# A change to a kernel

A Trainium2 kernel in raw Bass. Each change is traced through the code before it is run; then its result is given, and at the end why.

## The inputs

The reference program's inputs, by name, type and shape:

~~~text
x: float32 [6250, 256]
src: int32 [100000]
dst: int32 [100000]
edge_weight: float32 [100000]
L0_mix_W_qk: float32 [2, 256, 256]
L0_mix_b_qk: float32 [2, 256]
L0_mix_W_v: float32 [256, 256]
L0_mix_b_v: float32 [256]
L0_mix_gamma: float32 [256]
L0_mix_beta: float32 [256]
L0_ffn_gamma: float32 [256]
L0_ffn_beta: float32 [256]
L0_ffn_Wr: float32 [256, 8]
L0_ffn_br: float32 [8]
L0_ffn_W1: float32 [8, 256, 512]
L0_ffn_b1: float32 [8, 512]
L0_ffn_W2: float32 [8, 512, 256]
L0_ffn_b2: float32 [8, 256]
~~~

## The kernel

This version passes the check below. Parts that the changes do not touch are left out, as marked.

~~~python
from contextlib import ExitStack
import concourse.bass as bass
from concourse import mybir
F32 = mybir.dt.float32
BF16 = mybir.dt.bfloat16
I32 = mybir.dt.int32
U32 = mybir.dt.uint32
ALU = mybir.AluOpType
ACT = mybir.ActivationFunctionType
AX_X = mybir.AxisListType.X
P = 128
PI = 3.141592653589793
# ... lines 13 to 16 left out
def gnn_layer(nc, x, src, dst, edge_weight, W_qk, b_qk, W_v, b_v, bn_gamma, bn_beta,
              gamma, beta, Wr, br, W1, b1, W2, b2, out):
    N, D = x.shape
    NE = src.shape[0]
    NX, _, H = W1.shape
    KB = D // P
# ... lines 23 to 34 left out
    G = 3
# ... lines 36 to 54 left out
    LEVELS = 6
    NEWT = 2 * LEVELS
# ... lines 57 to 65 left out
    DC = D + 2 * NX + 2
    AVG = D + 2 * NX
# ... lines 68 to 73 left out
    with ctx:
# ... lines 75 to 134 left out
        chunk = Carve(R1)
        turned_rows = chunk(KB, G * P)
        assert chunk.at <= early_rows.at
        chunk.at = early_rows.at
# ... lines 139 to 146 left out
        last16 = chunk(G, dt=BF16)
# ... lines 148 to 155 left out
        Wc = chunk(G, P)
        Jt = chunk(G, P)
        chunk.at += (4 - G) * 14 * P
        at_both = chunk.at
        Both = chunk(G, D)
        chunk.at = at_both + 4 * D
        Bmat = chunk(G, D)
        Rt = chunk(G, D, dt=BF16)
        STm = chunk(G, D)
        GT = chunk(G, KB * P)
# ... lines 166 to 172 stand in the diff
        events_r = found_at(RC, BK * REC)
        events_h = found_at(HC, BK * HREC)
# ... lines 175 to 178 left out
        found_at.at = at_pick
        past_h, mask_h, picked_h = found_at(HC, BK + 1), found_at(HC, BK), found_at(HC, HREC, BK)
        assert found_at.at <= at_both
        found_at.at = at_pick
# ... lines 183 to 185 left out
        found_at.at = at_both
# ... lines 187 to 189 left out
        w_lo, w_hi, t_of, t_at, not_t, rank, is_pair, second, valid, ahead_by, span, same, both_in, factor_of, cos_of, sin_of, sign_of, less_of = [found_at(NCH) for _ in range(18)]
# ... lines 191 to 193 left out
        wk, wv, Pacc, wq, wqT, bn = [soft(KB, D) for _ in range(6)]
        bvB = soft(D)
        addrow = Pacc.rearrange("p k d -> p (k d)")[:, 0:DC]
        addhi = Pacc.rearrange("p k d -> p (k d)")[:, DC:DC + DC // 2].bitcast(BF16)
        turned0 = soft(KB, D)
# ... lines 199 to 210 left out
        before = tabled(CK * P)
# ... lines 212 to 241 left out
        ident = sb("ident", [P, P])
# ... lines 243 to 245 left out
        ones = sb("ones", [P, P])
# ... lines 247 to 273 left out
        flush = sb("flush", [P, 2, KB])
        calm = sb("calm", [P, 2, KB])
        seen = sb("seen", [P, 2, G])
        found = sb("found", [P, G])
        Mrot = sb("Mrot", [P, KB, D])
        comb = sb("comb", [P, KB, DC])
        small = sb("small", [P, 16])
        unread = sb("unread", [P, 8])
        bq_c = sb("bq_c", [P, KB])
# ... lines 283 to 286 left out
        bet_c = sb("bet_c", [P, KB])
        wr_s = sb("wr_s", [P, KB, NX])
        wrg = sb("wrg", [P, KB, NX])
        add_c = sb("add_c", [P, KB])
        stdv = sb("stdv", [P, NT])
        brB = sb("brB", [P, NX])
        b1c = sb("b1c", [P, NX, H // P])
        addparts = sb("addparts", [96, DC], BF16)
# ... lines 295 to 303 left out
        n_groups_i = sb("n_groups_i", [1, 1], I32)
# ... lines 305 to 346 left out
        bank = [twin_banks[i // 2][:, 512 * (i % 2):512 * (i % 2) + 512] for i in range(8)]
# ... lines 348 to 351 left out
        TB, apV, misc = bank[4], bank[5], bank[7]
        apM = [bank[6][:, 0:D], bank[5][:, D:2 * D]]
        S = {}
        for n in ("const consts tables edges keys_loaded bias_k wload xld0a xld0b xld1 xld2 xld3 xld4 xld5 xld_tail sines dve act pool pe ends_in "
                  "xn_ready xT_psum xT_done keys_psum ebias_ready exp_done exT_psum exT_done "
                  "mix_psum mix_acc LT_psum o1_psum W_done o2_psum Y_done Jt_own Lleft_own V_psum V_done M_psum M_done "
                  "blk_seen rows_in pos_seen recs_in found_own flds_own flds_ready taken Ot_ready scaled_rows TB_psum marks_ready Lready B_ready GT_psum GT_done Rt_ready ST_ready Y_ready D_psum D_done "
                  "incl_out ends_out angles_done rstd_ready ngroups combT_ok comb_pe comb_dve setup_own wrg_ok x2_psum x2_done "
                  "std_need squared std_done scl_ready z_ready msk_ready rank_psum slot_ready "
# ... lines 361 to 367 stand in the diff
            return nc.Fori(lo, hi, engines=bass.OrderedEngineSet([eng.engine]), head_slot={eng.engine: 0})
        def chain(eng, s):
# ... lines 370 to 379 left out
        def settle(eng):
            eng.sem_inc(S["dve_settled"] if eng is nc.vector else S["pool_settled"], 1)
        def parts_of(v):
            return v[0:EVEN], v[EVEN:EP]
        def bcast_row(ap, n):
            return ap.rearrange("(a n) -> a n", a=1).broadcast_to([P, n])
# ... lines 386 to 391 left out
        HIST, BASES, PAIR_SUMS, TURNED, ROW, BACK, TURNED_BACK, OVERS, U_A, U_B, SWAPPED = range(1, 12)
        ROWS_OF, FULL_ROWS, HISTORY, SCALES, FLUSHED = range(1, 6)
# ... lines 394 to 400 stand in the diff
            return HK if g < HG else RK
        def cells_of(g):
# ... lines 403 to 410 left out
        def cells_view(span):
            g0, g1, _ = span
# ... lines 413 to 450 left out
        def _(sp):
# ... lines 452 to 464 left out
            for dstt, s in ((hi_raw.bitcast(I32), src), (hj_raw.bitcast(I32), dst), (h_theta, edge_weight)):
                sp.dma_start(dstt, s[0:HP * HL].rearrange("(p l) -> p l", p=HP)).then_inc(S["edges_h"], 16)
# ... lines 467 to 473 left out
            sp.dma_start(wr_s[:, :, :], Wr.rearrange("(k p) e -> p k e", p=P)).then_inc(S["wload"], 16)
# ... lines 475 to 482 left out
            sp.dma_start(erec_d[NE:NE + 2 * P, :].rearrange("(p l) r -> p (l r)", l=2), padrec[:, :]).then_inc(S["erec_out"], 16)
            sp.dma_start(hrec_d[HP * HL:HP * HL + BK, :].rearrange("(o l) r -> o (l r)", o=1), zrow[0:1, 0:BK * HREC]).then_inc(S["hrec_out"], 16)
            sp.wait_ge(S["sines"], 4)
            for into, out_of in zip(parts_of(erec_d[0:NE, :].rearrange("(p l) r -> p (l r)", p=EP)), parts_of(erec.rearrange("p l r -> p (l r)"))):
                sp.dma_start(into, out_of).then_inc(S["erec_out"], 16)
            sp.wait_ge(S["edge_dve"], HEADED)
            sp.wait_ge(S["edge_pool"], HEADS)
            sp.dma_start(hrec_d[0:HP * HL, :].rearrange("(p l) r -> p (l r)", p=HP), hrec.rearrange("p l r -> p (l r)")).then_inc(S["hrec_out"], 16)
            sp.dma_start(incl_d[NB:NB + 1, :], zrow[0:1, 0:BL]).then_inc(S["incl_out"], 16)
            sp.wait_ge(S["edge_pool"], NUMBERS_OUT)
# ... lines 493 to 497 left out
            sp.dma_start(ends, ends_d.rearrange("a b -> (a b)").rearrange("(o n) -> o n", o=1).broadcast_to([P, NB])).then_inc(S["ends_in"], 16)
# ... lines 499 to 502 left out
            sp.wait_ge(S["erec_out"], 48)
            sp.wait_ge(S["hrec_out"], 32)
# ... lines 505 to 556 left out
        def _(pool):
# ... lines 558 to 635 left out
            pool.sem_inc(S["edge_pool"], 1)
# ... lines 637 to 640 left out
            pool.sem_inc(S["edge_pool"], 1)
# ... lines 642 to 644 left out
            pool.sem_inc(S["edge_pool"], 1)
            link(TSp(hrec[:, :, 0], h_incl, sums4[0:HP, 1:2], 1.0, ALU.add, ALU.mult))
            pool.sem_inc(S["edge_pool"], 1)
# ... lines 648 to 658 left out
            def gather_recs(k):
                pool.wait_ge(S["idx_set"], k + 2)
                settle(pool)
                for g in range(G):
                    nc.gpsimd.indirect_dma_start(
                        out=recs[:, g, :], out_offset=None, in_=erec_d,
                        in_offset=bass.IndirectOffsetOnAxis(ap=idx[:, 1, g:g + 1], axis=0)).then_inc(S["recs_in"], 16)
            def gather_pairs():
# ... lines 667 to 671 left out
                TSp(idx[:, 1, :], found[:, :], 0.5, None, ALU.mult).then_inc(S["idx_set"], 1)
                gather_recs(0)
            def gather_steps(k):
                pool.wait_ge(S["flds_own"], k * PERF)
                settle(pool)
                TSp(idx[:, 1, :], rawpos[:, :], float(NE), None, ALU.min).then_inc(S["idx_set"], 1)
                gather_recs(k)
# ... lines 679 to 683 left out
            def gather_head():
                for c in range(HC):
                    nc.gpsimd.indirect_dma_start(
                        out=events_h[:, c, :], out_offset=None, in_=hrec_d.rearrange("(b l) r -> b (l r)", l=BK),
                        in_offset=bass.IndirectOffsetOnAxis(ap=block_of[:, c:c + 1], axis=0)).then_inc(S["ev3"], 16)
            def fields(k):
# ... lines 690 to 695 left out
                pool.wait_ge(S["recs_in"], k * (16 * G) + 16 * G)
# ... lines 697 to 740 left out
            pool.wait_ge(S["erec_out"], 48)
# ... lines 742 to 746 left out
            pool.wait_ge(S["hrec_out"], 32)
# ... lines 748 to 751 left out
            pool.sem_inc(S["edge_pool"], 1)
# ... lines 753 to 758 left out
            pool.sem_inc(S["edge_pool"], 1)
# ... lines 760 to 764 left out
            gather_steps(1)
            fields(1)
# ... lines 767 to 772 left out
            nc.gpsimd.tensor_scalar(ident2, ident[:, :], 2.0, None, ALU.mult)
            nc.gpsimd.memset(STm[:, :, :], 0.0).then_inc(S["empty_group"], 1)
# ... lines 775 to 786 stand in the diff
            for i in range(3):
                part = addparts[32 * i:32 * i + 1, :]
                pl(nc.gpsimd.tensor_copy(addhi, addrow))
                pl(nc.gpsimd.tensor_copy(part, addhi[32 * i:32 * i + 1, :]))
# ... lines 791 to 796 stand in the diff
                    out=send_d, out_offset=bass.IndirectOffsetOnAxis(ap=slot_all[0:r, t, c:c + 1], axis=0),
                    in_=row_all[0:r, t, :], in_offset=None).then_inc(S["next_sent" if c else "top_sent"], 16)
# ... lines 799 to 803 left out
            def send_back(i, b, into):
                pool.wait_ge(S["y_done"], i + 3)
                settle(pool)
# ... lines 807 to 854 left out
        def _(act):
            eps, eps_sq = small[:, 0:1], small[:, 12:13]
            act.wait_ge(S["consts"], 1)
            def deviations(i):
                act.wait_ge(S["xstats_ok"], i + 1)
# ... lines 860 to 882 left out
            def turned_in(q):
                W, at = width(q), tile_at(q) * P
                act.wait_ge(S["xT_psum"], q + 1)
                if tile_at(q) * P + W > LATE_COL and q:
                    act.wait_ge(S["edge_pe"], HIST)
# ... lines 888 to 961 left out
            act.wait_ge(S["edge_pool"], HEAD_ANGLES)
# ... lines 963 to 987 left out
            act.wait_ge(S["edge_pool"], REST_ANGLES)
# ... lines 989 to 994 left out
            def onehot_rows(c, m):
# ... lines 996 to 998 left out
                if c >= RING:
                    act.wait_ge(S["T_psum"], c - RING + 1)
                nc.scalar.activation(onehot[:, c % RING, :], col0[:, :], ACT.Abs, bias=not_t[:, c:c + 1]).then_inc(S["abs_own"], 1)
                act.wait_ge(S["abs_own"], m)
                nc.scalar.activation(onehot[:, c % RING, :], onehot[:, c % RING, :], ACT.Relu, bias=1.0, scale=-1.0).then_inc(S["onehot_ok"], 1)
            def turned_back(into, done):
                act.wait_ge(S["pe"], done)
                nc.scalar.activation(into, TB.rearrange("p (a b) -> p a b", a=KB), ACT.Copy).then_inc(S["act"], 1)
# ... lines 1007 to 1016 left out
            act.wait_ge(S["lamstats_ok"], 1)
            nc.scalar.activation(small[:, 4:6], mvl[:, :, 1], ACT.Sqrt, bias=eps).then_inc(S["act"], 1)
            act.wait_ge(S["lamstats_ok"], 2)
            for kb in range(KB):
                last = nc.scalar.activation(bn[:, kb, :], lam[:, kb, :], ACT.Identity, bias=small[:, 10 + kb:11 + kb], scale=small[:, 8 + kb:9 + kb])
            last.then_inc(S["bn_ok"], 1)
            act.wait_ge(S["ngroups"], 1)
            n = act.value_load(n_groups_i[0:1, 0:1], min_val=1, max_val=4 * NE)
            def apply_v(k, g):
                act.wait_ge(S["V_psum"], k * G + (g + 1))
                nc.scalar.activation(Vs[:, :], apV[:, 0:D], ACT.Copy).then_inc(S["V_done"], 1)
            def moved_GT(k):
                for h, gs in enumerate(HALVES):
                    act.wait_ge(S["GT_psum"], k * 2 + (h + 1))
                    nc.scalar.activation(GT[:, gs[0]:gs[-1] + 1, :], gb[h][:, 0:len(gs), :], ACT.Copy).then_inc(S["GT_done"], 1)
            def better(k, lv):
                into = Yt if lv < LEVELS - 1 else Jt
                d = reach(lv)
                if lv == LEVELS - 1:
                    act.wait_ge(S["Jt_own"], k + 1)
                for hf, gs in enumerate(HALVES):
                    act.wait_ge(S["o2_psum"], k * NEWT + (2 * lv + hf + 1))
                    nc.scalar.activation(into[0:P - d, gs[0]:gs[-1] + 1, d:P], o2[hf][0:P - d, 0:len(gs), d:P], ACT.Copy).then_inc(S["Y_done"], 1)
            def left_of_L(k):
                act.wait_ge(S["Lready"], k + 1)
                nc.scalar.activation(Lleft[:, :, :], LmI[:, :, 0:P // 2], ACT.Copy).then_inc(S["Lleft_own"], 1)
            def inverse_so_far(k):
                act.wait_ge(S["Y_done"], k * NEWT + (2 * LEVELS))
                nc.scalar.activation(Jt[:, :, :], Yt[:, :, :], ACT.Copy).then_inc(S["Jt_own"], 1)
# ... lines 1046 to 1052 stand in the diff
                for g in gs:
                    last = nc.scalar.activation(into[:, g, :], ones_[:, g, :], ACT.Copy, scale=by[:, g:g + 1])
# ... lines 1055 to 1061 stand in the diff
            act.sem_inc(S["Y_done"], 2)
# ... lines 1063 to 1078 stand in the diff
                better(k, 4)
# ... lines 1080 to 1092 stand in the diff
                at = first_tile(q)
                dev = row_all[0:r, at:at + nt, DEV]
                for t in range(at, at + nt):
# ... lines 1096 to 1153 left out
        def _(dve):
# ... lines 1155 to 1158 left out
            own = chain(dve, S["dve_own"])
# ... lines 1160 to 1176 left out
            tail_stats().then_inc(S["xstats_ok"], 1)
            scales(0)
            row_stats("xld0a", 0, 4).then_inc(S["xstats_ok"], 1)
            scales(1)
            row_stats("xld0b", 4, 8).then_inc(S["xstats_ok"], 1)
# ... lines 1182 to 1186 left out
            def maxima(q):
# ... lines 1188 to 1190 left out
                nc.vector.reduce_max(grp_m[:, :], twin_banks[1][:, :].rearrange("p (b n) -> p b n", b=KB)[:, :, 0:W], AX_X).then_inc(S["dve"], 1)
# ... lines 1192 to 1219 left out
                nc.vector.tensor_tensor_scan(incl, in_i, in_j, 0.0, ALU.add, ALU.add).then_inc(S["edge_dve"], 1)
# ... lines 1221 to 1235 left out
                nc.vector.tensor_tensor_scan(h_incl, ones[0:HP, 0:1].broadcast_to([HP, HL]), h_last, 0.0, ALU.mult, ALU.add).then_inc(S["edge_dve"], 1)
            def take_counts():
                dve.wait_ge(S["pe"], 1)
                nc.vector.tensor_copy(sums4[:, :], misc[:, 0:4]).then_inc(S["edge_dve"], 1)
# ... lines 1240 to 1251 left out
                TT(hist_lo[h], by_block(ends_lo, h * half_c, (h + 1) * half_c, P), over_tiles(col16[0:EP, 0:P], half_c), ALU.is_equal).then_inc(S["edge_dve"], 1)
# ... lines 1253 to 1256 left out
                TT(head_hi, by_block(ends_hi16, PB, PB + PH, HC, HP), over_tiles(col16[0:HP, 0:HC], PH), ALU.is_equal).then_inc(S["edge_dve"], 1)
            def take_hist():
                dve.wait_ge(S["edge_pe"], HIST)
                nc.vector.tensor_copy(counted[:, :], misc[:, P:P + NCH]).then_inc(S["edge_dve"], 1)
# ... lines 1261 to 1293 left out
                nc.vector.tensor_tensor_scan(hrec[:, :, 4], h_prod, h_b, 0.0, ALU.mult, ALU.add).then_inc(S["edge_dve"], 1)
            def take_pairs():
                dve.wait_ge(S["edge_pe"], PAIR_SUMS)
                nc.vector.tensor_copy(sums3[:, :], misc[:, 4:7]).then_inc(S["edge_dve"], 1)
# ... lines 1298 to 1314 left out
                    dve.sem_inc(S["edge_dve"], 1)
# ... lines 1316 to 1343 left out
                dve.sem_inc(S["edge_dve"], 1)
# ... lines 1345 to 1361 left out
                nc.vector.tensor_tensor_scan(pair_T, ones[0:NCH, 0:1].broadcast_to([NCH, P]), misc[0:NCH, P:2 * P], 0.0, ALU.mult, ALU.add).then_inc(S["edge_dve"], 1)
# ... lines 1363 to 1371 left out
                dve.sem_inc(S["edge_dve"], 1)
# ... lines 1373 to 1387 left out
            row_stats("xld1", 8, 16).then_inc(S["xstats_ok"], 1)
# ... lines 1389 to 1395 left out
            row_stats("xld3", 24, 32).then_inc(S["xstats_ok"], 1)
# ... lines 1397 to 1406 left out
            row_stats("xld5", 40, 48).then_inc(S["xstats_ok"], 1)
# ... lines 1408 to 1421 left out
            def done(k, i, ins):
                ins.then_inc(S["hits_own"], 1)
                dve.wait_ge(S["hits_own"], k * PER + i)
# ... lines 1425 to 1456 left out
            def find_last(k):
                dve.wait_ge(S["D_psum"], k + 1)
                STT(lastw, misc[:, G * KB:G * KB + G], 0.0, single, ALU.is_equal, ALU.mult).then_inc(S["swap_ready"], 1)
            def first_guess(k):
                dve.wait_ge(S["LT_psum"], k + 1)
                at_least(dve, S["Jt_own"], k)
                at_least(dve, S["o2_psum"], k * NEWT)
                TT(Yt[:, :, :], TB[:, 0:G * P].rearrange("p (g n) -> p g n", g=G),
                   ident2.rearrange("p (a n) -> p a n", a=1).broadcast_to([P, G, P]), ALU.add).then_inc(S["Y_ready"], 1)
            def swap(k):
                dve.wait_ge(S["swap_ready"], k + 1)
                dve.wait_ge(S["ST_ready"], k + 1)
                for dst_, s_ in ((c_t, tgt), (c_o, oth), (c_cs, csb), (c_co, cob), (c_last, lastw), (c_cz, cz)):
                    nc.vector.tensor_copy(dst_, s_)
                nc.vector.tensor_copy(last16, lastw).then_inc(S["swapped"], 1)
                dve.wait_ge(S["swapped"], k + 1)
            def factor(k, lv):
                for hf, gs in enumerate(HALVES):
                    dve.wait_ge(S["o1_psum"], k * NEWT + (2 * lv + hf + 1))
                    w = P - reach(lv)
                    TT(Wc[:, gs[0]:gs[-1] + 1, 0:w], o1[hf][:, 0:len(gs), 0:w], over_tiles(ident2[:, 0:w], len(gs)),
                       ALU.add).then_inc(S["W_done"], 1)
# ... lines 1479 to 1486 left out
            def rows_read(k):
                dve.wait_ge(S["scaled_rows"], k * 4 + 4)
                TT(Both[:, :, D - 1], Both[:, :, D - 1], c_cz, ALU.add).then_inc(S["Bsum_own"], 1)
                dve.wait_ge(S["Bsum_own"], k + 1)
                TT(Bmat[:, :, :], Bmat[:, :, :], Both[:, :, :], ALU.add).then_inc(S["B_ready"], 1)
            def apply_m(k, g):
                for kb in range(KB):
                    dve.wait_ge(S["M_psum"], k * (2 * G) + (2 * g + kb + 1))
# ... lines 1495 to 1501 stand in the diff
            def rank_rows(c):
                g, i = c // CK, c % CK
                n = (i + 1) * P
                at = i * (i + 1) // 2 * P
                dve.wait_ge(S["row_psum"], g + 1)
                STT(matched[:, g % 2, at:at + n], bank[5 + g % 2][:, 0:n], t_of[:, c:c + 1], before[:, CK * P - n:CK * P], ALU.is_equal, ALU.mult,
                    accum_out=rank[:, c:c + 1]).then_inc(S["rank_own"], 1)
            def onehot_rows(c):
                if c >= RING:
                    dve.wait_ge(S["T_psum"], c - RING + 1)
                TS(onehot[:, c % RING, :], col1b, t_of[:, c:c + 1], None, ALU.is_equal).then_inc(S["onehot_dve"], 1)
            def place_events(c):
                K = ranks_of(c // CK)
                dve.wait_ge(S["rank_own"], c + 1)
                if c >= RING_P:
                    dve.wait_ge(S["T_psum"], c - RING_P + 1)
                STT(placed[:, c % RING_P, 2:2 + WIDE * K].rearrange("p (w k) -> p w k", w=WIDE), over_tiles(col0[:, 0:K], WIDE), rank[:, c:c + 1],
                    parts[:, c, :].rearrange("p (w a) -> p w a", a=1).broadcast_to([P, WIDE, K]), ALU.is_equal, ALU.mult).then_inc(S["placed_ok"], 1)
            def build_composites():
                tl = el
                dve.wait_ge(S["T_psum"], NCH)
# ... lines 1523 to 1533 left out
                nc.vector.tensor_reduce(bad[:, 5:6], over.rearrange("p b g -> p (b g)"), AX_X, ALU.add).then_inc(S["pair_dve"], 1)
# ... lines 1535 to 1549 left out
                last.then_inc(S["pair_dve"], 1)
                dve.wait_ge(S["edge_pe"], OVERS)
                tl(nc.vector.tensor_reduce(bad[:, 7:8], bank[6][:, 0:KB], AX_X, ALU.add))
                tl(TT(bad[:, 7:8], bad[:, 7:8], bad[:, 0:1], ALU.add))
# ... lines 1554 to 1559 stand in the diff
                for kb in range(KB):
                    last = nc.vector.bn_stats(lamstats[:, kb, :], lam[:, kb, :])
# ... lines 1562 to 1564 left out
                last.then_inc(S["lamstats_ok"], 1)
# ... lines 1566 to 1578 left out
                dve.wait_ge(S["edge_pe"], U_A)
# ... lines 1580 to 1584 left out
                dve.wait_ge(S["edge_pe"], U_B)
# ... lines 1586 to 1590 left out
                TT(bn_shift, bn_shift, bnb_c[:, :], ALU.add).then_inc(S["lamstats_ok"], 1)
                dve.sem_inc(S["pair_dve"], 1)
                TT(mixab[:, 0, :], cs, ab[:, :, 1], ALU.mult)
                tl(TT(cs, cs, ab[:, :, 0], ALU.mult))
                dve.wait_ge(S["edge_pe"], SWAPPED)
# ... lines 1596 to 1601 left out
                nc.vector.tensor_copy(flush[:, 0, :], hist3[:, :, 0, STEPS])
                tl(nc.vector.tensor_copy(flush[:, 1, :], hist3[:, :, 1, STEPS]))
                tl(nc.vector.copy_predicated(flush[:, :, :].rearrange("p a k -> p (a k)"), slow.broadcast_to([P, 2 * KB]), calm[:, :, :].rearrange("p a k -> p (a k)")))
                dve.sem_inc(S["pair_dve"], 1)
            mix_step(NG12 - 2)
            for kb in range(KB):
                last = nc.vector.tensor_copy(Mrot[:, kb, kb * P:(kb + 1) * P], ident[:, :])
            last.then_inc(S["M_ready"], 1)
            dve.wait_ge(S["wload"], 16 * 10)
# ... lines 1611 to 1616 stand in the diff
            event_rows()
            mix_step(NG12)
# ... lines 1619 to 1639 left out
            for c in range(NCH):
# ... lines 1641 to 1648 left out
                if c == 26:
# ... lines 1650 to 1656 left out
                    last.then_inc(S["pair_dve"], 1)
# ... lines 1658 to 1661 left out
            build_L(0)
            dve.wait_ge(S["M_ready"], 1)
# ... lines 1664 to 1671 stand in the diff
                factor(k, 0)
                swap(k)
# ... lines 1674 to 1732 stand in the diff
            nc.vector.memset(ohb[:, :, :], 0.0)
            nc.vector.memset(topd[:, :], 0.0)
# ... lines 1735 to 1738 left out
            xl = own
# ... lines 1740 to 1743 left out
            def mark(name, ins):
                own.n[0] += 1
                ins.then_inc(S["dve_own"], 1)
                at_own[name] = own.n[0]
            def after_own(name):
                dve.wait_ge(S["dve_own"], at_own[name])
# ... lines 1750 to 1957 left out
        def _(pe):
# ... lines 1959 to 2001 left out
            def histogram():
# ... lines 2003 to 2008 left out
                last.then_inc(S["edge_pe"], 1)
            def bases():
# ... lines 2011 to 2013 left out
                mm(misc[:, 3 * P:3 * P + NCH], ones[:, :], counted[:, :], start=True, stop=True).then_inc(S["edge_pe"], 1)
            def pair_totals():
# ... lines 2016 to 2018 left out
                last.then_inc(S["edge_pe"], 1)
            def turn_factors():
                pe.wait_ge(S["edge_dve"], GAM_IN)
                mm(misc[0:NCH, 0:P], factor_of, ident[:, :], start=True, stop=True)
                mm(misc[0:NCH, P:2 * P], is_pair, ident[:, :], start=True, stop=True).then_inc(S["edge_pe"], 1)
            def chunk_totals():
                pe.wait_ge(S["edge_dve"], SCANNED)
                mm(misc[0:1, 2 * P:2 * P + NCH], gam_T[:, P - 1:P], ident[0:NCH, 0:NCH], start=True, stop=True)
                mm(misc[0:NCH, 2 * P + NCH:2 * P + NCH + 1], tri[0:NCH, 0:NCH], pair_T[:, P - 1:P], start=True, stop=True).then_inc(S["edge_pe"], 1)
            def chunk_starts():
                pe.wait_ge(S["edge_dve"], CARRIED)
                mm(misc[0:NCH, 2 * P + NCH + 1:2 * P + NCH + 2], gam_row[0:1, 0:NCH], ones[0:1, 0:1], start=True, stop=True).then_inc(S["edge_pe"], 1)
            def turn_back():
                pe.wait_ge(S["edge_dve"], RESCALED)
                mm(misc[:, 3 * P:3 * P + NCH], gam_T, ident[0:NCH, 0:NCH], start=True, stop=True)
                mm(misc[:, 3 * P + NCH:3 * P + 2 * NCH], pair_T, ident[0:NCH, 0:NCH], start=True, stop=True).then_inc(S["edge_pe"], 1)
# ... lines 2035 to 2063 left out
            def apply_v(k, g):
                pe.wait_ge(S["M_done"], k * G + (g + 1))
                pe.wait_ge(S["GT_done"], k * 2 + (g // 2 + 1))
                for kb in range(KB):
                    last = mm(apV[:, 0:D], GT[:, g, kb * P:(kb + 1) * P], Mrot[:, kb, :], start=(kb == 0), stop=(kb == KB - 1))
                last.then_inc(S["V_psum"], 1)
            def apply_m(k, g):
# ... lines 2071 to 2077 stand in the diff
                pe.wait_ge(S["Lready"], k + 1)
                for g in range(G):
                    last = tr(TB[:, g * P:(g + 1) * P], LmI[:, g, :], ident[:, :])
# ... lines 2081 to 2085 left out
                last.then_inc(S["D_psum"], 1)
            def count_writes(k):
# ... lines 2088 to 2101 stand in the diff
                    if g == HALVES[g // 2][-1]:
                        last.then_inc(S["GT_psum"], 1)
            def residual(k, lv):
                for hf in range(2):
                    if lv == 0:
                        pe.wait_ge(S["Y_ready"], k + 1)
                    else:
                        pe.wait_ge(S["Y_done"], k * NEWT + (2 * lv + hf + 1))
# ... lines 2110 to 2116 left out
            def better(k, lv):
                for hf in range(2):
                    pe.wait_ge(S["W_done"], k * NEWT + (2 * lv + hf + 1))
                    if lv == 0:
                        pe.wait_ge(S["Y_done"], k * NEWT + (hf + 1))
                    d = reach(lv)
                    for g in HALVES[hf]:
                        last = mm(o2[hf][0:P - d, g % 2, d:P], Wc[:, g, 0:P - d], Yt[:, g, d:P], start=True, stop=True)
                    last.then_inc(S["o2_psum"], 1)
# ... lines 2126 to 2128 left out
            def spread_rows(g):
                if g == 0:
                    pe.wait_ge(S["edge_dve"], GAM_IN)
                if g >= 2:
                    pe.wait_ge(S["rank_own"], CK * (g - 1))
# ... lines 2134 to 2136 left out
                last.then_inc(S["row_psum"], 1)
            def put_events(c):
# ... lines 2139 to 2141 left out
                pe.wait_ge(S["placed_ok"], c + 1)
                pe.wait_ge(S["onehot_dve"] if by_vector(c) else S["onehot_ok"], (c + 1) // 4 if by_vector(c) else c + 1 - c // 4)
# ... lines 2144 to 2146 left out
                last.then_inc(S["T_psum"], 1)
# ... lines 2148 to 2152 left out
            def values():
                pe.wait_ge(S["act"], P_MOVED)
                pe.wait_ge(S["rank_own"], NCH)
                for db in range(KB):
                    for kb in range(KB):
                        last = mm(bank[5][:, db * D:(db + 1) * D], PT[:, kb, db * P:(db + 1) * P], wv[:, kb, :],
                                  start=(kb == 0), stop=(kb == KB - 1))
                last.then_inc(S["pe"], 1)
# ... lines 2161 to 2183 stand in the diff
                for kb in range(KB):
                    last = mm(bank[1][:, rb * D:(rb + 1) * D], bn[:, kb, rb * P:(rb + 1) * P], wqT[:, kb, :],
# ... lines 2186 to 2203 left out
            values()
            pe.wait_ge(S["pair_dve"], FULL_ROWS)
# ... lines 2206 to 2212 stand in the diff
                    for kb in range(KB):
                        last = mm(bank[2 + h][:, (g % 2) * 3 * HS:(g % 2 + 1) * 3 * HS].rearrange("p (w k) -> p w k", w=3),
                                  turned_rows[:, kb, g * P:(g + 1) * P], hist3[:, kb, :, 0:HS], start=(kb == 0), stop=(kb == KB - 1))
                last.then_inc(S["edge_pe"], 1)
# ... lines 2217 to 2264 stand in the diff
                    last = tr(TB[:, b * D + a * P:b * D + (a + 1) * P], turned0[:, a, b * P:(b + 1) * P], ident[:, :])
            last.then_inc(S["comb_pe"], 1)
            for ib in range(KB):
                for a in range(KB):
                    last = mm(bank[6][:, ib * NX:(ib + 1) * NX], turned0[:, a, ib * P:(ib + 1) * P], comb[:, a, D + NX:AVG],
# ... lines 2270 to 2276 stand in the diff
                if j > 2:
                    pe.wait_ge(S["x2_done"], j - 2)
                for t in range(2 * h, min(2 * h + 2, nt)):
                    into = sums[j % 3][0:r, t % 2, :]
                    mm(into, onesb[0:96, 0:r], addparts[:, :], start=True, stop=False)
                    for kb in range(KB):
                        at = (first_tile(q) + t) * P
                        last = mm(into, xnT[:, kb, at:at + r], comb[:, kb, :], start=False, stop=(kb == KB - 1))
# ... lines 2285 to 2369 left out
~~~

## The check

Each version is built for the chip and then run in the instruction-level simulator with its race detector on. The run must end, and the outputs must be finite and agree with the reference within bounds. A version can fail by a data race, a semaphore race, a deadlock, NaN or inf, wrong values, a read of memory that it has not written, or a refusal by the build. The simulator fills memory that was never written with NaN and refuses most reads of bytes that still belong to an earlier tile. The race detector takes semaphore waits and drains, with what follows from them, as order. Queue order serves between TensorE's matmuls and transposes, except in the row-tile case below; on another engine it does not order a compute instruction's write after an earlier compute instruction's read, whatever the distance. It also counts as data races, when nothing orders them, two engines on one PSUM bank and 32-partition quadrant, reads included; two matmuls from different row tiles of one tiling mode into one bank and quadrant; and two Pool instructions in which different Q7 cores both read or both write the same 16 partitions, the cores being counted from each operand's start partition. A wait on an engine's compute instruction covers its earlier compute instructions. Most reads of SBUF or PSUM bytes last written under another tensor's name are refused, padding included.

## Change 1, to the kernel above

~~~diff
--- before.py
+++ after.py
@@ -166,7 +166,7 @@
         Vs = chunk(D)
         ident2 = chunk(P)
         col0b = chunk(D, dt=BF16)
-        PT, base_T = [chunk(KB, D) for _ in range(2)]
+        PT = chunk(KB, D)
         lam = R1[:, at_both - KB * D:at_both].rearrange("p (k d) -> p k d", k=KB)
         found_at = Carve(R1)
         found_at.at = 3 * 4 * D
@@ -361,7 +361,7 @@
                   "w_loaded bias_loaded ends_ready pads0 pads1 zeros_out entry_ready entry_psum tiles_ready top_sent next_sent gates_ok xt0 xt1 xm0 xm1 dest_ready back_own "
                   "xmT_psum xmT_done w1_own b1_loaded h_psum hT_done y_psum y_done ysc0 ysc1 "
                   "first0 first1 mixed u_done t_done wexp_need wexp_done "
-                  "ev0 ev1 ev2 ev3 abs_own onehot_ok onehot_dve row_psum rank_own placed_ok T_psum Bsum_own xstats_ok pn_ok pT_ok lamstats_ok bn_ok hits_own M_ready comb_moved addrow_ok addparts_ok parts_made dve_settled pool_settled idx_set dve_own edge_dve edge_pool edge_pe pair_dve edges_h erec_out hrec_out empty_group swap_ready swapped").split():
+                  "ev0 ev1 ev2 ev3 abs_own onehot_ok onehot_dve row_psum rank_own placed_ok T_psum Bsum_own xstats_ok writes_seen lamstats_ok bn_ok hits_own M_ready comb_moved addrow_ok addparts_ok parts_made dve_settled pool_settled idx_set dve_own edge_dve edge_pool edge_pe pair_dve edges_h erec_out hrec_out empty_group swap_ready swapped").split():
             S[n] = sem("s_" + n)
         block = ctx.enter_context(nc.Block())
         def loop(eng, lo, hi):
@@ -394,7 +394,7 @@
         PERF, ANGLES = 15, 9
         TOTALS, P_TURNED, VALUES, WQ_TURNED, ROW_ADDED, LOGIT_ADDED, BASE = range(1, 8)
         P_MOVED, WQ_MOVED, LAM_ROOTS = range(7, 10)
-        AT_SUMS, AT_ADD, AT_LOGITS = 480, 496, 500
+        AT_SUMS, AT_ADD, AT_LOGITS = 256, 272, 276
         LATE_COL = 3584
         half_c = PB // 2
         def ranks_of(g):
@@ -775,12 +775,7 @@
             pool.wait_ge(S["empty_group"], 1)
             pool.sem_inc(S["B_ready"], 1)
             gather_steps(2)
-            pool.wait_ge(S["ngroups"], 1)
-            n = pool.value_load(n_groups_i[0:1, 0:1], min_val=1, max_val=4 * NE)
-            with loop(pool, 0, n) as k:
-                fields(k + 2)
-                gather_steps(k + 3)
-            pool.wait_ge(S["recs_in"], n * (16 * G) + 3 * 16 * G)
+            pool.wait_ge(S["recs_in"], 3 * 16 * G)
             settle(pool)
             pool.wait_ge(S["addrow_ok"], 1)
             pl = chain(pool, S["addparts_ok"])
@@ -791,6 +786,13 @@
                 if i < 2:
                     pl(TTp(addrow, addrow, addhi, ALU.subtract))
             pool.sem_inc(S["parts_made"], 1)
+            pool.wait_ge(S["ngroups"], 1)
+            n = pool.value_load(n_groups_i[0:1, 0:1], min_val=1, max_val=4 * NE)
+            with loop(pool, 0, n) as k:
+                fields(k + 2)
+                gather_steps(k + 3)
+            pool.wait_ge(S["recs_in"], n * (16 * G) + 3 * 16 * G)
+            settle(pool)
             def send_row(t, c):
                 r = P if t < FULL else TAIL
                 nc.gpsimd.indirect_dma_start(
@@ -1046,7 +1048,7 @@
             def scaled(k, which, gs):
                 act.wait_ge(S["Ot_ready" if which else "Rt_ready"], k + 1)
                 if which == 0:
-                    act.wait_ge(S["GT_psum"], k * 2 + 2)
+                    act.wait_ge(S["M_done"], k * G + 1)
                 else:
                     act.wait_ge(S["B_ready"], k + 1)
                 into, ones_, by = ((Bmat, Rt, c_cs), (Both, Ot, c_co))[which]
@@ -1055,7 +1057,7 @@
                 last.then_inc(S["scaled_rows"], 1)
             def last_writes(k):
                 act.wait_ge(S["Rt_ready"], k + 1)
-                act.wait_ge(S["M_psum"], k * (2 * G) + 2 * G)
+                act.wait_ge(S["M_done"], k * G + 1)
                 for g in range(G):
                     last = nc.scalar.activation(STm[:, g, :], Rt[:, g, :], ACT.Copy, scale=c_last[:, g:g + 1])
                 last.then_inc(S["ST_ready"], 1)
@@ -1063,16 +1065,12 @@
             act.wait_ge(S["empty_group"], 1)
             act.sem_inc(S["ST_ready"], 1)
             with loop(act, 0, n) as k:
-                moved_GT(k)
                 left_of_L(k)
                 better(k, 0)
-                apply_v(k, 0)
                 scaled(k, 0, (0, 1))
                 better(k, 1)
-                apply_v(k, 1)
                 scaled(k, 0, HALVES[1])
                 better(k, 2)
-                apply_v(k, 2)
                 scaled(k, 1, (0, 1))
                 better(k, 3)
                 scaled(k, 1, HALVES[1])
@@ -1080,13 +1078,11 @@
                 inverse_so_far(k)
                 last_writes(k)
                 better(k, 5)
+                moved_GT(k)
+                apply_v(k, 0)
                 pair_angles(k + 2)
-            moved_GT(n)
-            apply_v(n, 0)
-            apply_v(n, 1)
-            act.wait_ge(S["pe"], BASE)
-            nc.scalar.activation(base_T, bank[1].rearrange("p (a b) -> p a b", a=KB), ACT.Copy).then_inc(S["comb_moved"], 1)
-            apply_v(n, 2)
+                apply_v(k, 1)
+                apply_v(k, 2)
             table_of(ACT.Sqrt)
             def norms(q, nt=4, r=P):
                 act.wait_ge(S["std_need"], q + 1)
@@ -1495,7 +1491,8 @@
                     last = STT(Mrot[:, kb, :], Mrot[:, kb, :], keep[:, g, kb:kb + 1], apM[kb], ALU.mult, ALU.add)
                 last.then_inc(S["M_done"], 1)
             def kept(k):
-                dve.wait_ge(S["M_done"], k * G + (G + 1))
+                dve.wait_ge(S["writes_seen"], k + 1)
+                dve.wait_ge(S["M_done"], k * G + 1)
                 TS(keep[:, :, :], misc[:, 0:G * KB].rearrange("p (g k) -> p g k", g=G), -1.0, 1.0, ALU.mult,
                    ALU.add).then_inc(S["D_done"], 1)
                 dve.wait_ge(S["D_done"], k + 1)
@@ -1554,6 +1551,7 @@
                 tl(TS(bad[:, 8:9], bad[:, 7:8], 0.5, None, ALU.is_gt))
                 TS(n_groups_i[:, :], bad[0:1, 8:9], float(RAWS), 1.0, ALU.mult, ALU.add).then_inc(S["ngroups"], 1)
                 dve.wait_ge(S["pe"], VALUES)
+                nc.vector.memset(addrow[:, D + NX:DC], 0.0)
                 for kb in range(KB):
                     last = STT(lam[:, kb, :], bank[5][:, kb * D:(kb + 1) * D], rsum[:, kb:kb + 1], bvB[:, :], ALU.mult, ALU.add)
                 tl(last)
@@ -1611,6 +1609,8 @@
             for kb in range(KB):
                 last = TS(wrg[:, kb, :], wr_s[:, kb, :], gam_c[:, kb:kb + 1], None, ALU.mult)
             last.then_inc(S["wrg_ok"], 1)
+            nc.vector.memset(comb[:, :, AVG:DC], 0.0)
+            nc.vector.memset(addparts[:, :], 0.0)
             dve.wait_ge(S["xn_ready"], NG12 + 1)
             pick_head()
             mix_step(NG12 - 1)
@@ -1664,8 +1664,20 @@
             dve.wait_ge(S["mix_acc"], NG12 + 1)
             dve.sem_inc(S["M_done"], 1)
             dve.wait_ge(S["empty_group"], 1)
+            dve.wait_ge(S["pe"], ROW_ADDED)
+            nc.vector.tensor_copy(add_c[:, :], bank[6][:, AT_ADD:AT_ADD + KB])
+            TT(brB[:, :], bank[6][:, AT_SUMS + NX:AT_SUMS + 2 * NX], brB[:, :], ALU.add)
+            nc.vector.tensor_copy(addrow[:, 0:D], bank[6][:, 0:D])
+            for kb in range(KB):
+                last = STT(comb[:, kb, D + NX:AVG], bank[6][:, AT_SUMS:AT_SUMS + NX], -1.0 / D, wrg[:, kb, :], ALU.mult, ALU.add)
+            last.then_inc(S["setup_own"], 1)
             first_guess(0)
+            dve.wait_ge(S["setup_own"], 1)
+            own(nc.vector.tensor_reduce(addrow[:, AVG:AVG + 1], addrow[:, 0:D], AX_X, ALU.add))
+            TS(addrow[:, AVG:AVG + 1], addrow[:, AVG:AVG + 1], 1.0 / D, None, ALU.mult)
             find_last(0)
+            dve.wait_ge(S["pe"], LOGIT_ADDED)
+            nc.vector.tensor_copy(addrow[:, D:D + NX], bank[6][:, AT_LOGITS:AT_LOGITS + NX]).then_inc(S["addrow_ok"], 1)
             n = dve.value_load(n_groups_i[0:1, 0:1], min_val=1, max_val=4 * NE)
             with loop(dve, 0, n) as k:
                 k1 = k + 1
@@ -1674,59 +1686,40 @@
                 take_fields(k1)
                 targets_rows(k)
                 other_rows(k)
+                factor(k, 1)
                 find_hits(k1, (0, 1))
-                factor(k, 1)
-                apply_m(k, 0)
+                factor(k, 2)
                 find_hits(k1, HALVES[1])
-                factor(k, 2)
+                factor(k, 3)
                 find_latest(k1)
-                apply_m(k, 1)
-                factor(k, 3)
+                factor(k, 4)
+                rows_read(k)
+                factor(k, 5)
+                kept(k)
                 mark_latest(k1)
-                apply_m(k, 2)
-                factor(k, 4)
                 own_reads(k1)
                 other_part(k1)
                 build_L(k1)
-                factor(k, 5)
-                rows_read(k)
+                apply_m(k, 0)
+                first_guess(k1)
                 find_last(k1)
-                kept(k)
-                first_guess(k1)
-            pl = own
-            pl(nc.vector.memset(comb[:, :, AVG:DC], 0.0))
-            nc.vector.memset(addparts[:, :], 0.0)
-            nc.vector.memset(addrow[:, D + NX:DC], 0.0)
-            dve.wait_ge(S["pe"], ROW_ADDED)
-            nc.vector.tensor_copy(add_c[:, :], misc[:, AT_ADD:AT_ADD + KB])
-            TT(brB[:, :], misc[:, AT_SUMS + NX:AT_SUMS + 2 * NX], brB[:, :], ALU.add)
-            nc.vector.tensor_copy(addrow[:, 0:D], misc[:, P:P + D])
+                apply_m(k, 1)
+                apply_m(k, 2)
+            dve.wait_ge(S["M_done"], n * G + 1)
             for kb in range(KB):
-                last = STT(comb[:, kb, D + NX:AVG], misc[:, AT_SUMS:AT_SUMS + NX], -1.0 / D, wrg[:, kb, :], ALU.mult, ALU.add)
-            last.then_inc(S["setup_own"], 1)
-            dve.wait_ge(S["setup_own"], 1)
-            pl(nc.vector.tensor_reduce(addrow[:, AVG:AVG + 1], addrow[:, 0:D], AX_X, ALU.add))
-            pl(TS(addrow[:, AVG:AVG + 1], addrow[:, AVG:AVG + 1], 1.0 / D, None, ALU.mult))
-            apply_m(n, 0)
-            dve.wait_ge(S["pe"], LOGIT_ADDED)
-            nc.vector.tensor_copy(addrow[:, D:D + NX], misc[:, AT_LOGITS:AT_LOGITS + NX]).then_inc(S["addrow_ok"], 1)
-            apply_m(n, 1)
-            dve.wait_ge(S["comb_moved"], 1)
-            TT(base_T[:, :, D - 1], base_T[:, :, D - 1], flush[:, 1, :], ALU.add).then_inc(S["comb_dve"], 1)
-            apply_m(n, 2)
+                last = TS(Mrot[:, kb, :], Mrot[:, kb, :], flush[:, 0, kb:kb + 1], None, ALU.mult)
+            own(last)
+            own(TT(Mrot[:, :, D - 1], Mrot[:, :, D - 1], flush[:, 1, :], ALU.add))
             dve.wait_ge(S["recs_in"], n * (16 * G) + 3 * 16 * G)
             dve.wait_ge(S["flds_ready"], n + 2)
             dve.wait_ge(S["Y_ready"], n + 1)
-            dve.wait_ge(S["comb_dve"], 1)
-            dve.wait_ge(S["M_done"], n * G + (G + 1))
-            for kb in range(KB):
-                last = STT(turned0[:, kb, :], Mrot[:, kb, :], flush[:, 0, kb:kb + 1], base_T[:, kb, :], ALU.mult, ALU.add)
-            last.then_inc(S["combT_ok"], 1)
+            dve.wait_ge(S["pe"], BASE)
+            TT(turned0, bank[1].rearrange("p (a b) -> p a b", a=KB), Mrot[:, :, :], ALU.add).then_inc(S["combT_ok"], 1)
             dve.wait_ge(S["comb_pe"], 1)
             for kb in range(KB):
                 last = STT(comb[:, kb, 0:D], TB[:, kb * D:(kb + 1) * D], 1.0, zrow[:, 0:D], ALU.mult, ALU.add, accum_out=csum[:, kb:kb + 1])
             last.then_inc(S["comb_dve"], 1)
-            dve.wait_ge(S["comb_dve"], 2)
+            dve.wait_ge(S["comb_dve"], 1)
             TS(comb[:, :, AVG], csum[:, :], 1.0 / D, None, ALU.mult)
             dve.wait_ge(S["comb_pe"], 2)
             nc.vector.tensor_copy(comb[:, :, D:D + NX], bank[6][:, 0:KB * NX].rearrange("p (a e) -> p a e", a=KB)).then_inc(S["comb_dve"], 1)
@@ -2071,7 +2064,7 @@
                 pe.wait_ge(S["V_done"], k * G + (g + 1))
                 if g == 0:
                     pe.wait_ge(S["GT_done"], k * 2 + 2)
-                    pe.wait_ge(S["ST_ready"], k + 1)
+                    pe.wait_ge(S["ST_ready"], k + 2)
                 for rb in range(KB):
                     mm(apM[rb], STm[:, g, rb * P:(rb + 1) * P], Vs[:, :], start=True, stop=True).then_inc(S["M_psum"], 1)
             def turn_L(k):
@@ -2088,14 +2081,15 @@
                 pe.wait_ge(S["Rt_ready"], k + 1)
                 for g in range(G):
                     for kb in range(KB):
-                        mm(misc[:, g * KB + kb:g * KB + kb + 1], Rt[:, g, kb * P:(kb + 1) * P], last16[:, g:g + 1],
-                           start=True, stop=True)
+                        last = mm(misc[:, g * KB + kb:g * KB + kb + 1], Rt[:, g, kb * P:(kb + 1) * P], last16[:, g:g + 1],
+                                  start=True, stop=True)
+                last.then_inc(S["writes_seen"], 1)
             def transform(k):
                 pe.wait_ge(S["M_done"], k * G + 1)
-                pe.wait_ge(S["B_ready"], k + 1)
+                pe.wait_ge(S["B_ready"], k + 2)
                 for g in range(G):
                     if g % 2 == 0:
-                        pe.wait_ge(S["Y_done"], k * NEWT + (g // 2 + 1))
+                        pe.wait_ge(S["Y_done"], k * NEWT + (NEWT + g // 2 + 1))
                     for kb in range(KB):
                         last = mm(gb[g // 2][:, g % 2, kb * P:(kb + 1) * P], Bmat[:, g, kb * P:(kb + 1) * P], Jt[:, g, :],
                                   start=True, stop=True)
@@ -2161,23 +2155,23 @@
             def router_sums():
                 pe.wait_ge(S["wrg_ok"], 1)
                 for kb in range(KB):
-                    mm(misc[:, AT_SUMS:AT_SUMS + NX], ones[:, :], wrg[:, kb, :], start=(kb == 0), stop=(kb == KB - 1))
+                    mm(bank[6][:, AT_SUMS:AT_SUMS + NX], ones[:, :], wrg[:, kb, :], start=(kb == 0), stop=(kb == KB - 1))
                 for kb in range(KB):
-                    mm(misc[:, AT_SUMS + NX:AT_SUMS + 2 * NX], bet_c[:, kb:kb + 1].broadcast_to([P, P]), wr_s[:, kb, :], start=(kb == 0), stop=(kb == KB - 1))
+                    mm(bank[6][:, AT_SUMS + NX:AT_SUMS + 2 * NX], bet_c[:, kb:kb + 1].broadcast_to([P, P]), wr_s[:, kb, :], start=(kb == 0), stop=(kb == KB - 1))
             def added_row():
                 pe.wait_ge(S["bn_ok"], 1)
                 for kb in range(KB):
-                    mm(misc[:, P:P + D], bq_c[:, kb:kb + 1].broadcast_to([P, P]), bn[:, kb, :],
+                    mm(bank[6][:, 0:D], bq_c[:, kb:kb + 1].broadcast_to([P, P]), bn[:, kb, :],
                        start=(kb == 0), stop=(kb == KB - 1))
                 for rb in range(KB):
                     for kb in range(KB):
-                        last = mm(misc[:, AT_ADD + rb:AT_ADD + rb + 1], bn[:, kb, rb * P:(rb + 1) * P], bq_c[:, kb:kb + 1],
+                        last = mm(bank[6][:, AT_ADD + rb:AT_ADD + rb + 1], bn[:, kb, rb * P:(rb + 1) * P], bq_c[:, kb:kb + 1],
                                   start=(kb == 0), stop=(kb == KB - 1))
                 last.then_inc(S["pe"], 1)
             def added_logits():
                 pe.wait_ge(S["setup_own"], 1)
                 for a in range(KB):
-                    last = mm(misc[:, AT_LOGITS:AT_LOGITS + NX], add_c[:, a:a + 1].broadcast_to([P, P]), comb[:, a, D + NX:AVG],
+                    last = mm(bank[6][:, AT_LOGITS:AT_LOGITS + NX], add_c[:, a:a + 1].broadcast_to([P, P]), comb[:, a, D + NX:AVG],
                               start=(a == 0), stop=(a == KB - 1))
                 last.then_inc(S["pe"], 1)
             def base_rows(rb):
@@ -2206,7 +2200,6 @@
             mm(bank[6][:, 0:KB], ones[:, :], bad[:, 5:7], start=True, stop=True).then_inc(S["edge_pe"], 1)
             turn_weights(wq)
             pe.wait_ge(S["pair_dve"], ROWS_OF)
-            router_sums()
             pe.wait_ge(S["pair_dve"], HISTORY)
             for h in range(2):
                 for g in HALVES[h]:
@@ -2217,48 +2210,42 @@
             pe.wait_ge(S["pair_dve"], SCALES)
             mm(bank[5][:, 0:2 * G], swapper[:, :], ab[:, :, :].rearrange("p g w -> p (g w)"), start=True, stop=True).then_inc(S["edge_pe"], 1)
             pe.wait_ge(S["ngroups"], 1)
+            router_sums()
             for _ in range(6):
                 mm(bank[6][:, 0:P], ident[:, :], ident[:, :], start=True, stop=True)
             added_row()
             turn_L(0)
             count_later(0)
+            added_logits()
             n = pe.value_load(n_groups_i[0:1, 0:1], min_val=1, max_val=4 * NE)
             with loop(pe, 0, n) as k:
-                transform(k)
                 residual(k, 0)
                 spread_targets(k + 1)
                 better(k, 0)
-                apply_v(k, 0)
                 residual(k, 1)
-                apply_m(k, 0)
                 better(k, 1)
                 residual(k, 2)
-                apply_v(k, 1)
                 better(k, 2)
-                apply_m(k, 1)
                 residual(k, 3)
-                apply_v(k, 2)
                 better(k, 3)
-                apply_m(k, 2)
                 residual(k, 4)
                 better(k, 4)
                 residual(k, 5)
                 count_writes(k)
+                better(k, 5)
+                transform(k)
+                apply_v(k, 0)
+                apply_m(k, 0)
                 count_later(k + 1)
                 turn_L(k + 1)
-                better(k, 5)
-            transform(n)
-            apply_v(n, 0)
-            added_logits()
-            apply_m(n, 0)
+                apply_v(k, 1)
+                apply_m(k, 1)
+                apply_v(k, 2)
+                apply_m(k, 2)
             base_rows(0)
-            apply_v(n, 1)
-            apply_m(n, 1)
             base_rows(1).then_inc(S["pe"], 1)
-            apply_v(n, 2)
-            apply_m(n, 2)
-            for _ in range(10):
-                mm(TB[:, 0:P], ident[:, :], ident[:, :], start=True, stop=True)
+            for _ in range(3):
+                mm(bank[0][:, 0:P], ident[:, :], ident[:, :], start=True, stop=True)
             pe.wait_ge(S["combT_ok"], 1)
             for a in range(KB):
                 for b in range(KB):
@@ -2270,7 +2257,7 @@
                               start=(a == 0), stop=(a == KB - 1))
             last.then_inc(S["comb_pe"], 1)
             pe.wait_ge(S["parts_made"], 1)
-            pe.wait_ge(S["comb_dve"], 3)
+            pe.wait_ge(S["comb_dve"], 2)
             def sum_pe(q, h):
                 nt, r = group(q)
                 j = half_of(q, h)
~~~

### Trace

1. The hunks in order.
 - `base_T` leaves R1; `PT` stays.
 - Semaphores `pn_ok pT_ok` go and `writes_seen` comes.
 - `AT_SUMS, AT_ADD, AT_LOGITS` move from 480, 496, 500 to 256, 272, 276.
 - Pool builds `addparts` before its group loop.
 - ACT: `scaled`, `last_writes` wait on `M_done`; `moved_GT`, `apply_v` go to the end of the same trip; the tail for group n goes.
 - DVE: `kept` waits `writes_seen`; memsets of `addrow`, `comb`, `addparts` come earlier; router setup precedes the loop; the loop is reordered; the flush acts on `Mrot` in place.
 - PE: `ST_ready`, `B_ready`, `Y_done` waits shift by one group; `count_writes` signals; router sums move from `misc` to bank 6; `transform`, `apply_v`, `apply_m` follow `better(k, 5)`; dummy matmuls use bank 0; the last `comb_dve` wait becomes 2.

2. Layout. The old offsets give 2·NX = 16, so NX = 8; `misc[:, P:P + D]` with one bank and G*P within TB fits D = 256, KB = 2. New bank 6 columns are 0..255, 256..271, 272..273, 276..283, disjoint and below 512. DC is 274; `addrow` plus `addhi` is 274 + 137 = 411 words, inside Pacc's 512. `chunk(KB, D)` yields one view; before it was a list of two, now direct, so `PT[:, kb, ...]` still indexes a view.

3. Does the one-group shift balance? `B_ready` starts at 1 and each `rows_read` adds 1: `transform(k)` at k+2 waits for this group's rows. `ST_ready` likewise reaches k+2 after `last_writes(k)`. `Y_done` starts at 2 and gains 12 a trip; level 5, half h, brings 12k + 2 + 10 + h + 1 = 12k + 13 + h. `transform` asks 12k + 12 + g//2 + 1: 13 for g = 0, 14 for g = 2 at k = 0; 37 and 38 at k = 2. Those are exactly the halves of `Jt`, whose other parts come from `inverse_so_far`, ahead through `Jt_own`. The empty group vanishes with its n+1st trip, so V_psum, M_psum and GT_psum end at 3n, 6n and 2n, all consumed inside the loop.

4. `M_done` starts at 1 and ends trip k at 3k + 4. `apply_v(k, g)` on PE asks 3k + g + 1: g = 0 is met by the previous group, g = 1 by `apply_m(k, 0)` on DVE. After the loop DVE asks 3n + 1, the full total. No mismatch.

5. Can the new trip deadlock? PE: `residual(k, 0)` needs `first_guess(k)`, before the loop for k = 0 and at the end of DVE's previous trip otherwise. `count_writes(k)` needs only `Rt_ready` among printed waits; `better(k, 5)` needs `factor(k, 5)`, which DVE issues before `kept(k)`. DVE then builds group k+1 and meets `apply_m(k, 0)`. PE reaches that through `transform`, `moved_GT`, `apply_v`. ACT's `last_writes(k)` asks M_done 3k + 1, already there. PE's `count_later(k+1)`, `turn_L(k+1)` follow `apply_m(k, 0)`; DVE's `first_guess`, `find_last` follow it too, with `build_L(k1)` before. `apply_m(k, 1)` comes next on both. No cycle among the printed lines.

6. ACT's `pair_angles(k + 2)` waits for Pool's fields. Pool first needs `addrow_ok`, which DVE gives before its loop. DVE needs ROW_ADDED, setup, `D_psum` 1 and LOGIT_ADDED; PE issues `added_row`, `turn_L(0)`, `count_later(0)`, `added_logits` in that order, and the last needs `setup_own`, raised before `first_guess(0)`. ACT raises `bn_ok` before its loop. This closes. Pool's gathers 0, 1 and 2 make the new recs_in count 3·48; the loop adds n·48.

7. Who still reads what gets overwritten? `Bmat`: `scaled(k, 0)` waits M_done 3k + 1, past DVE's last read of a product that PE made after `transform(k-1)`. `STm`: the same value covers `apply_m(k-1)`. `c_last`: `swap(k)` waits ST_ready k+1, past `last_writes(k-1)`. `last16` and `Rt`: PE's `count_writes(k-1)` is covered by `writes_seen` in `kept(k-1)`. `keep`: `kept(k)` waits M_done 3k + 1. `GT`: GT_psum comes after PE's earlier `apply_v`; the Trainium skill's TensorE page states that matmuls complete in program order. `Vs`: `apply_v(k, 1)` follows `apply_m(k, 0)` on PE.

8. Bank 7: is `kept` reading `misc` while PE writes it? `writes_seen` rises on the last of six matmuls. The next printed writer is the `count_later(k+1)` side. PE reaches it after `apply_m(k, 0)`; its waits on group k+1's flags are left out. The marks it counts come from DVE lines after `kept`, which waits D_done, so the read is over if those marks are awaited. `find_last(k)` reads before `swap`, hence before `Rt_ready` and `count_writes(k)`.

9. Bank 6. DVE's read of OVERS ends in `tl` before `ngroups`, and `router_sums` now stands after that wait. The six dummies touch 0..127 and may clear written-bits but not data (the PSUM page); the sums are complete by then. DVE reads after ROW_ADDED; PE's next write there is `added_logits`, after `setup_own` on the last of those reads. The logits copy precedes `rows_read(0)`, and `apply_m(0, 0)` stands behind B_ready 2. No collision.

10. Do `transform`'s `gb` banks meet other readers? Their allocation and that of `spread_targets` are left out. The old PE ran `residual(k, 0)` beside ACT's `moved_GT(k)` with only printed waits between, suggesting `gb` apart from `o1`. If a late reader such as `mark_latest(k1)` used a `gb` bank, `transform` at B_ready k+2 would not cover it. That remains a small open risk, not a finding.

11. Bank 5: `apply_v` writes after M_done, `apply_m` after V_done, as the two halves require. TB: `turn_L(k+1)` follows `residual`'s Y_ready k+1. At the end DVE waits Y_ready n+1 before raising `combT_ok`, which PE needs to write TB. `base_rows` in bank 1 follows `apply_m(n-1, 2)`, behind all GT_done; DVE reads bank 1 after BASE while dummies go to bank 0.

12. The early memsets. `addrow[:, D + NX:DC]` is cleared after VALUES, when the transposed P has been consumed, and `tl(last)` covers it before later writes. `comb` and `addparts` are own tensors; Pool writes `addparts` after `addrow_ok`, a later DVE instruction. The `TS` on AVG carries no increment, but the later `addrow_ok` copy covers it, and its input was waited by `own`. `addrow` is thus wholly written before Pool reads it.

13. Flush. Old: Mrot·flush0 + (base with flush1 added in column D-1). New: Mrot scaled, column added, then bank 1 added; algebraically the same. Both Mrot writes go through `own`, and M_done 3n + 1 follows PE's last read. The final `TT` has one PSUM input, legal on VectorE. `comb_dve` now rises twice; DVE waits 1 and PE waits 2. The write of `comb[:, :, AVG]` precedes the second increment.

14. Forecast. No fault follows from the printed lines. The riskiest new access is `kept` reading `misc` right after `count_writes`, closed by `dve.wait_ge(S["writes_seen"], k + 1)`. What remains are unseen bank assignments and unseen uses of removed names. A pass is expected.

Verdict before the run: it passes the check (chance of passing: 82 in 100).

### Result

The version passed the check. It also gave the right result on a Trainium2 chip.

## Why change 1 passed

A near version failed with a data race:

~~~text
RaceCondition: Serialization hazard (Pool instruction with Q7 core 2 reading SBUF partitions 32-47 then Pool instruction with Q7 core 0 reading SBUF partitions 32-47): the earlier instruction completes at semaphore $145 >= 144 and engine Pool has only waited for $145 >= 96 when the current instruction issues; two Q7 cores both reading, or both writing, the same 16 SBUF partitions at the same time can corrupt data and hang the Pool engine (seen on trn2 hardware). Make the Pool engine wait for the earlier instruction's completion before it issues the current one.
Earlier instruction:
[cut]
~~~

From that version to this one:

~~~diff
--- before.py
+++ after.py
@@ -776,4 +776,6 @@
             pool.sem_inc(S["B_ready"], 1)
             gather_steps(2)
+            pool.wait_ge(S["recs_in"], 3 * 16 * G)
+            settle(pool)
             pool.wait_ge(S["addrow_ok"], 1)
             pl = chain(pool, S["addparts_ok"])
~~~

The most fragile place is Pool's move of the `addparts` work ahead of its group loop. `gather_steps(2)` now comes just before it, and its three indirect DMAs each add 16 to `recs_in`; with G = 3 the total reaches 3·48 = 144. The last earlier wait is in `fields(1)`: 1·48 + 48 = 96. These are the message's two numbers, so $145 is `recs_in`. Completion at 144 fits the last gather of `gather_steps(2)`.

The copies then read `addhi[32 * i:32 * i + 1, :]`. At i = 1 the operand starts at partition 32, so core 0 reads partitions 32-47, while a full-height Pool operand of the gather puts core 2 there. Likely pair: that gather reading `idx[:, 1, g:g + 1]`, and this copy; the printed part of the message names neither instruction.

The near version differs only by lacking `pool.wait_ge(S["recs_in"], 3 * 16 * G)` and `settle(pool)`. The wait supplies the 144. Before the change, `pool.wait_ge(S["recs_in"], n * (16 * G) + 3 * 16 * G)` stood ahead of the same copies.

The rule is in the message and the check: two Pool instructions in which different Q7 cores read the same 16 partitions need a wait between them. The Trainium skill's GPSIMD page adds that consecutive Pool instructions are no barrier between cores.

The trace in hindsight. The forecast rests on steps 2 to 13, whose counts hold when redone: `Y_done` 13 and 14 at k = 0, `M_done` 3n + 1 at the end, 411 words in Pacc.

The near version's risk was missed. Step 6 says the gathers "make the new recs_in count 3·48", which is right, but takes it as a count only and never asks which Q7 cores read partitions 32-47. Step 14 names `kept` as the riskiest access instead; its closing line is sound.

Step 8 (flag waits of `count_later`), step 10 (`gb`) and part of step 11 (bank 1 behind GT_done) rested on left-out lines, and so did `pair_angles` in step 6. The pass settles these doubts for the simulator's run.

To carry over. When Pool work with an operand starting at a partition such as 32 is moved to just after an indirect gather, check that Pool waits for the gather's full semaphore count first, since different Q7 cores may read the same 16 partitions.
